# A change to a kernel

A Trainium2 kernel in raw Bass. Each change is traced through the code before it is run; then its result is given, and at the end why.

## The inputs

From the reference program:

~~~python
kernel_name = 'mk_conv_seq_d4_conv_nhwc768_r4_56dfe1'
~~~

The reference program's inputs, by name, type and shape:

~~~text
x: float32 [8, 16, 16, 192]
L0_conv_n1_w: float32 [192]
L0_conv_n1_b: float32 [192]
L0_conv_qkv_w: float32 [192, 576]
L0_conv_qkv_b: float32 [576]
L0_conv_proj_w: float32 [192, 192]
L0_conv_proj_b: float32 [192]
L0_conv_rel_pos_h: float32 [27, 16]
L0_conv_rel_pos_w: float32 [27, 16]
L0_conv_n2_w: float32 [192]
L0_conv_n2_b: float32 [192]
L0_conv_lin1_w: float32 [192, 768]
L0_conv_lin1_b: float32 [768]
L0_conv_lin2_w: float32 [768, 192]
L0_conv_lin2_b: float32 [192]
L1_conv_ln1_g: float32 [192]
L1_conv_ln1_b: float32 [192]
L1_conv_qkv_w: float32 [192, 576]
L1_conv_qkv_b: float32 [576]
L1_conv_proj_w: float32 [192, 192]
L1_conv_proj_b: float32 [192]
L1_conv_rel_pos_h: float32 [27, 16]
L1_conv_rel_pos_w: float32 [27, 16]
L1_conv_ln2_g: float32 [192]
L1_conv_ln2_b: float32 [192]
L1_conv_mlp_w1: float32 [192, 768]
L1_conv_mlp_b1: float32 [768]
L1_conv_mlp_w2: float32 [768, 192]
L1_conv_mlp_b2: float32 [192]
L2_conv_w1r: float32 [8, 24, 24]
L2_conv_w1i: float32 [8, 24, 24]
L2_conv_b1r: float32 [8, 24]
L2_conv_b1i: float32 [8, 24]
L2_conv_w2r: float32 [8, 24, 24]
L2_conv_w2i: float32 [8, 24, 24]
L2_conv_b2r: float32 [8, 24]
L2_conv_b2i: float32 [8, 24]
L3_conv_w1: float32 [2, 8, 24, 24]
L3_conv_b1: float32 [2, 8, 24]
L3_conv_w2: float32 [2, 8, 24, 24]
L3_conv_b2: float32 [2, 8, 24]
~~~

## The kernel

This version passes the check below. Parts that the changes do not touch are left out, as marked.

~~~python
import concourse.bass as bass
from concourse import mybir
from contextlib import ExitStack
F32 = mybir.dt.float32
F32R = mybir.dt.float32r
BF16 = mybir.dt.bfloat16
ALU = mybir.AluOpType
ACT = mybir.ActivationFunctionType
AX = mybir.AxisListType
B, HH, WW, C = 8, 16, 16, 192
PAIRS = B // 2
WS = 14
NH, HD = 12, 16
HALF = WS // 2 * WS
WIN = WS * WS
CUT = 2 * (HH * WW - WIN)
TOK = 2 * HH * WW
TILES = 5
SIZE = [HALF] * 4 + [CUT]
START = [HALF * t for t in range(5)]
KEYS = [HALF] * 4 + [CUT + 1]
G = C // 96
HG = NH // G
KSLOT = 4 * HD
RW = 2 * WS
QSLOT = KSLOT + 2 * RW
RT = 2 * WS - 1
UROW = 2 * RT * NH
MLP = 4 * C
MC = MLP // 128
QSCALE = HD ** -0.5
EPS = [1e-5, 1e-6]
BIG = -1.0e30
QUAD = 4
QUADS = NH // QUAD
CK = CUT + 2
CLASSES = 128
FREQ = HH * (WW // 2 + 1)
FC = FREQ // 2
LAMBDA = 0.01
FWD = [1.0 / 16, 1.0]
INV = [1.0 / 16, 1.0 / 256]
def unit_order():
    order = []
    for k in range(2 * QUADS):
        heads = [(k // QUADS, QUAD * (k % QUADS) + e) for e in range(QUAD)]
        cut = [(None, 2 * k - 2), (None, 2 * k - 1)] if 1 <= k <= QUADS else []
        order += heads[:1] + cut[:1] + heads[1:2] + cut[1:] + heads[2:]
    return order
SEQ = unit_order()
STEPS = len(SEQ)
SLOTS = [(j, part) for j, (a, _) in enumerate(SEQ) for part in (("full",) if a is not None else ("pad", "cut"))]
S_BANKS = (0, 1, 6, 7)
OUT_BANKS = (4, 5)
def slot(j, part):
    return SLOTS.index((j, part))
def quad(j):
    a, h = SEQ[j]
    if a is not None:
        k = QUADS * a + h // QUAD
        return k % 2, h % QUAD == 0, h % QUAD == QUAD - 1
    return h // 2 % 2, h % 2 == 0, h % 2 == 1
OUT_UNITS = [j for j in range(STEPS) if quad(j)[2]]
def free_output(j):
    mine = [n for n, u in enumerate(OUT_UNITS) if u < j and quad(u)[0] == quad(j)[0]]
    return mine[-1] + 1 if mine else 0
def build(nc, d):
    with ExitStack() as ctx:
        def sb(name, shape):
            return ctx.enter_context(nc.sbuf_tensor(name, shape, F32))
        def sem(name):
            return ctx.enter_context(nc.semaphore(name))
        bank = [ctx.enter_context(nc.psum_tensor(f"bank{i}", [128, 512], F32)) for i in range(8)]
# ... lines 74 to 80 left out
def attention_loop(nc, d, bank, setup, preset, weights, ident, half_pow):
    with ExitStack() as ctx:
        def sb(name, shape, dtype=F32):
            return ctx.enter_context(nc.sbuf_tensor(name, shape, dtype))
        def sem(name):
            return ctx.enter_context(nc.semaphore(name))
# ... lines 87 to 94 left out
        affine = [sb(f"affine{l}", [96, 4, G]) for l in range(2)]
        q_class = sb("q_class", [CLASSES, CUT], BF16)
        cut_mask = sb("cut_mask", [CLASSES, 2 * CK], BF16)
        pad_mask = sb("pad_mask", [CLASSES, 2 * WIN], BF16)
        pad_keys = sb("pad_keys", [QSLOT, WIN], F32R)
        x_in = sb("x_in", [128, TILES, C])
# ... lines 101 to 113 left out
        QT = 3
# ... lines 115 to 126 left out
        PS = 4
# ... lines 128 to 135 left out
        names = ("x_loaded moments_ready rstd_ready veps_ready xn_ready xT_done xT_lo xT_hi q_done q_copied "
                 "qT_done qT_lo qT_hi dist_done dist_lo dist_hi dist_stored kv_done kv_hi kv_lo kT_done k_even "
                 "k_odd q_hi q_placed rel_placed qaug_done qaug_act qaug_dve scores_done max_ready exp_done "
                 "inv_ready probs_ready probsT_done probsT_hi probsT_lo pv_done oT_ready proj_done base_ready "
                 "mid_ready midb_ready up_done gelu_done down_done out_ready stored order_dve").split()
        S = {n: sem(n) for n in names}
        rel_loaded = [sem(f"rel_loaded{t}") for t in range(TILES)]
        PER = dict(moments_ready=10, veps_ready=10, rstd_ready=10, xn_ready=10, xT_done=2, xT_lo=2, xT_hi=2,
                   q_done=5, q_copied=5, qT_done=1, qT_lo=1, qT_hi=1, dist_done=10, dist_lo=5, dist_hi=5,
                   dist_stored=80, kv_done=5, kv_hi=5, kv_lo=5, kT_done=10, k_even=10, k_odd=10, q_hi=5, q_placed=5,
                   rel_placed=5, qaug_done=15, qaug_act=8, qaug_dve=7, scores_done=len(SLOTS), max_ready=STEPS,
                   exp_done=STEPS, inv_ready=STEPS, probs_ready=STEPS, probsT_done=STEPS, probsT_hi=STEPS,
                   probsT_lo=STEPS, pv_done=STEPS, oT_ready=len(OUT_UNITS), proj_done=5, base_ready=1, mid_ready=5,
                   midb_ready=1, up_done=6, gelu_done=6, down_done=5, out_ready=5, order_dve=39)
        block = ctx.enter_context(nc.Block())
        def need(eng, name, n, k):
            eng.wait_ge(S[name], n * PER[name] + k)
        def v_parts(t):
            v = v_pad[0:KEYS[t], t, :, :].rearrange("p h s -> p (h s)")
            return [bass.AP(v.tensor, v.offset + HD * z, [v.ap[0], [QUAD * 128, QUADS], [128 + 32, QUAD], [1, HD]])
                    for z in range(2)]
        SETUP = 16 * (13 * 2 + 5)
        @block.sync
        def _(sp):
            def load(dst, src):
                sp.dma_start(dst, src).then_inc(setup, 16)
            def load_x(i):
                sp.dma_start(x_in[0:HALF, 0:4, :],
                             d["x"][i, 0:4 * HALF, :].rearrange("(t n) c -> n t c", t=4)).then_inc(S["x_loaded"], 16)
                sp.dma_start(x_in[0:CUT, 4, :], d["x"][i, 4 * HALF:TOK, :]).then_inc(S["x_loaded"], 16)
            load_x(0)
            load(ident[:, :], d["ident"])
            load(stage[:, 0:CUT], d["q_class"])
            load(stage[:, CUT:CUT + 2 * CK], d["cut_mask"])
            load(stage[:, CUT + 2 * CK:CUT + 2 * CK + 2 * WIN], d["pad_mask"])
            load(stage[KSLOT:QSLOT, 1024:1024 + TOK + 2], d["onehot"])
            for l in range(2):
# ... lines 173 to 186 left out
            U, UO = d["dist"].tensor, UROW * TOK
            def gather(t, l, part, dims, first, at, count):
                src = bass.AP(U, l * UO + first, dims + [[1, WS * NH]])
                sp.dma_start(rel[at:at + count, t, part * WS * NH:(part + 1) * WS * NH], src)\
                    .then_inc(rel_loaded[t], 16)
            with sp.Fori(0, PAIRS) as i:
                for l in range(2):
# ... lines 194 to 200 left out
                    R, D = UROW, NH
# ... lines 202 to 237 left out
        def _(pool):
# ... lines 239 to 251 left out
            def rsqrt(n, l, k):
                for t in range(TILES):
                    c = 5 * (k - 1) + t + 1
                    need(pool, "moments_ready", n, c)
                    g.tensor_tensor(veps[:, t:t + 1], moments[:, t, 1:2], eps[:, l, 0:1], ALU.add)\
                        .then_inc(S["veps_ready"], 1)
                    need(pool, "veps_ready", n, c)
                    g.tensor_tensor(rstd[:, t:t + 1], veps[:, t:t + 1], half_pow[:, 0:1], ALU.pow)\
                        .then_inc(S["rstd_ready"], 1)
            def normalise(n, j):
                need(pool, "inv_ready", n, j + 1)
                rows, k, m, step = (HALF, 2, WIN, WIN) if SEQ[j][0] is not None else (CUT, 2, CUT + 1, CK)
                p = probs[0:rows, j % PS, 0:k * step].rearrange("p (k m) -> p k m", k=k)[:, :, 0:m]
                g.tensor_tensor(p, p, inv_sum[0:rows, j % PS, 0:k].unsqueeze(2).to_broadcast([rows, k, m]),
                                ALU.mult).then_inc(S["probs_ready"], 1)
            def add_bias(dst, src, b):
                g.tensor_tensor(dst[0:HALF, 0:4, :], src[0:HALF, 0:4, :],
                                b[0:HALF, :].unsqueeze(1).to_broadcast([HALF, 4, C]), ALU.add)
                return g.tensor_tensor(dst[0:CUT, 4, :], src[0:CUT, 4, :], b[0:CUT, :], ALU.add)
# ... lines 271 to 285 left out
            with pool.Fori(0, PAIRS) as i:
                for l in range(2):
# ... lines 288 to 293 left out
                    for t in range(TILES):
                        place_q(n, t)
                    for j in range(STEPS):
                        normalise(n, j)
                    rsqrt(n, l, 2)
# ... lines 299 to 301 left out
        def _(dve):
# ... lines 303 to 308 left out
            dve.wait_ge(preset, PRESETS)
            v.tensor_copy(q_class[:, :], stage[:, 0:CUT]).then_inc(weights, 1)
            v.tensor_copy(cut_mask[:, :], stage[:, CUT:CUT + 2 * CK]).then_inc(weights, 1)
            v.tensor_copy(pad_mask[:, :], stage[:, CUT + 2 * CK:CUT + 2 * CK + 2 * WIN]).then_inc(weights, 1)
            hot = stage[KSLOT:QSLOT, 1024:1024 + TOK + 2]
            v.tensor_copy(pad_keys[KSLOT:QSLOT, :], hot[:, 0:WIN]).then_inc(weights, 1)
# ... lines 315 to 318 left out
            def after(n, ins):
                chain[0] += 1
                ins.then_inc(S["order_dve"], 1)
                need(dve, "order_dve", n, chain[0])
# ... lines 323 to 335 left out
            def normal(n, src, k, t):
                need(dve, "moments_ready", n, 5 * (k - 1) + t + 1)
                need(dve, "rstd_ready", n, 5 * (k - 1) + t + 1)
                v.tensor_scalar(xn[0:SIZE[t], t, :], src[0:SIZE[t], t, :], moments[0:SIZE[t], t, 0:1],
                                rstd[0:SIZE[t], t:t + 1], ALU.subtract, ALU.mult).then_inc(S["xn_ready"], 1)
            def attend(n, j):
                a, h = SEQ[j]
                sl = j % PS
                if a is not None:
                    k = slot(j, "full")
                    need(dve, "scores_done", n, k + 1)
                    v.tensor_reduce(neg_max[0:HALF, sl, 0:2], bank[S_BANKS[k % 4]][0:HALF, 0:2 * WIN]
                                    .rearrange("p (r m) -> p r m", r=2), AX.X, ALU.max,
                                    negate=True).then_inc(S["max_ready"], 1)
                    return
                k = slot(j, "pad")
                need(dve, "scores_done", n, k + 1)
                v.tensor_reduce(neg_pad[:, :], bank[S_BANKS[k % 4]][0:CUT, 0:2 * WIN]
                                .rearrange("p (r m) -> p r m", r=2), AX.X, ALU.max, negate=True)
                k = slot(j, "cut")
                need(dve, "scores_done", n, k + 1)
                s = bank[S_BANKS[k % 4]][0:CUT, 0:2 * CK].rearrange("p (e m) -> p e m", e=2)
                after(n, v.tensor_reduce(neg_real[:, :], s[:, :, 0:CUT], AX.X, ALU.max, negate=True))
                after(n, v.tensor_tensor(neg_pad[:, :], neg_pad[:, :], s[:, :, CUT], ALU.subtract))
                after(n, v.tensor_tensor(neg_max[0:CUT, sl, :], neg_real[:, :], neg_pad[:, :], ALU.min))
                v.tensor_tensor(pad_bias[:, sl, :], s[:, :, CUT], neg_max[0:CUT, sl, :], ALU.add)\
                    .then_inc(S["max_ready"], 1)
            def invert(n, j):
                sl = j % PS
                need(dve, "exp_done", n, j + 1)
                rows = HALF if SEQ[j][0] is not None else CUT
                if SEQ[j][0] is None:
                    mass = probs[0:CUT, sl, 0:2 * CK].rearrange("p (e m) -> p e m", e=2)[:, :, CUT]
                    after(n, v.tensor_tensor(row_sum[0:CUT, sl, :], row_sum[0:CUT, sl, :], mass, ALU.add))
                v.reciprocal(inv_sum[0:rows, sl, :], row_sum[0:rows, sl, :]).then_inc(S["inv_ready"], 1)
            def probsT_low(n, j):
                need(dve, "probsT_hi", n, j + 1)
                rows, m = (HALF, 4 * HALF) if SEQ[j][0] is not None else (CUT + 1, 2 * CUT)
                v.tensor_tensor(probsT[0:rows, j % 2, 1, 0:m], bank[2 + j % 2][0:rows, 0:m],
                                probsT[0:rows, j % 2, 0, 0:m].bitcast(F32), ALU.subtract)\
                    .then_inc(S["probsT_lo"], 1)
            def copy_odd(n, t):
                for b in range(2):
                    need(dve, "kT_done", n, 2 * t + b + 1)
                    v.tensor_copy(k_aug[0:KSLOT, 6 * b + 1:6 * b + 6:2, START[t]:START[t] + KEYS[t]],
                                  bank[6 + b][KSLOT:128, 0:3 * KEYS[t]].rearrange("p (k m) -> p k m", k=3))\
                        .then_inc(S["k_odd"], 1)
            def place_rel(n, t):
                dve.wait_ge(rel_loaded[t], n * (32 if t < 4 else 192) + (32 if t < 4 else 192))
                if t >= QT:
                    need(dve, "qaug_done", n, 3 * (t - QT) + 3)
                q = q_tok[0:SIZE[t], t % QT, :].rearrange("p (h s) -> p h s", s=QSLOT)
                src = rel[0:SIZE[t], t, :].rearrange("p (r h) -> p h r", h=NH)
                after(n, v.tensor_copy(q[:, :, KSLOT:KSLOT + RW], src))
                v.tensor_tensor(q[:, :, KSLOT + RW:QSLOT], src, q[:, :, KSLOT:KSLOT + RW].bitcast(F32), ALU.subtract)\
                    .then_inc(S["rel_placed"], 1)
            def copy_qaug(n, t):
                for b in range(3):
                    c = 3 * t + b
                    if c % 2:
                        need(dve, "qaug_done", n, c + 1)
                        v.tensor_copy(q_aug[:, 4 * b:4 * b + 4, START[t]:START[t] + SIZE[t]],
                                      bank[4 + c % 4][0:QSLOT, 0:4 * SIZE[t]].rearrange("p (k m) -> p k m", k=4))\
                            .then_inc(S["qaug_dve"], 1)
            with dve.Fori(0, PAIRS) as i:
                for l in range(2):
# ... lines 402 to 411 left out
                    v.tensor_copy(qT[:, 0, :], bank[0][0:96, :]).then_inc(S["qT_lo"], 1)
                    for t in range(TILES):
                        need(dve, "dist_done", n, 2 * t + 1)
                        v.tensor_copy(dist[0:SIZE[t], t, :].rearrange("p (r h) -> p r h", h=NH)[:, :, 0:HG],
                                      bank[2 + 2 * t % 4][0:SIZE[t], 0:2 * RT * HG]
                                      .rearrange("p (r h) -> p r h", h=HG)).then_inc(S["dist_lo"], 1)
                    for t in range(TILES):
                        need(dve, "kv_hi", n, t + 1)
                        k = k_tok[0:KEYS[t], t % 2, :].rearrange("p (h d z c) -> p h d z c", d=2, z=2, c=HD)
                        src = bank[t % 2][0:KEYS[t], 0:C].rearrange("p (h c) -> p h c", c=HD)
                        wide = [KEYS[t], NH, 2, HD]
                        v.tensor_tensor(k[:, :, :, 1, :], src.unsqueeze(2).to_broadcast(wide),
                                        k[:, :, :, 0, :].bitcast(F32), ALU.subtract)
                        hi, lo = v_parts(t)
                        v.tensor_tensor(lo, bank[t % 2][0:KEYS[t], C:2 * C].rearrange("p (q e c) -> p q e c", e=QUAD, c=HD),
                                        hi.bitcast(F32), ALU.subtract).then_inc(S["kv_lo"], 1)
                        if t >= 1:
                            copy_odd(n, t - 1)
                    copy_odd(n, TILES - 1)
                    for t in range(TILES):
                        if t >= QT:
                            copy_qaug(n, t - QT)
                        place_rel(n, t)
                    for t in range(TILES - QT, TILES):
                        copy_qaug(n, t)
                    for j in range(STEPS + 3):
                        if j < STEPS:
                            attend(n, j)
                        if 1 <= j <= STEPS:
                            invert(n, j - 1)
                        if j >= 3:
                            probsT_low(n, j - 3)
                    def add_attention(t):
                        need(dve, "proj_done", n, t + 1)
                        v.tensor_tensor(x_mid[l][0:SIZE[t], t, :], bank[2 + t % 2][0:SIZE[t], 0:C],
                                        x_mid[l][0:SIZE[t], t, :], ALU.add).then_inc(S["mid_ready"], 1)
                    need(dve, "base_ready", n, 1)
                    residual_norm(n, x_mid[l], 2, ("mid_ready", n), add_attention)
                    need(dve, "xT_done", n, 2)
                    v.tensor_scalar(xT[0:96, 0, 0:TOK], bank[0][0:96, :], affine[l][:, 2, 0:1], affine[l][:, 3, 0:1],
                                    ALU.mult, ALU.add).then_inc(S["xT_lo"], 1)
                    need(dve, "midb_ready", n, 1)
                    def add_mlp(t):
                        need(dve, "down_done", n, t + 1)
                        v.tensor_tensor(x_mid[l][0:SIZE[t], t, :], bank[2 + t % 4][0:SIZE[t], 0:C],
                                        x_mid[l][0:SIZE[t], t, :], ALU.add).then_inc(S["out_ready"], 1)
                    assert chain[0] == PER["order_dve"], chain[0]
                    if l == 0:
                        chain[0] = 0
                        residual_norm(n + 1, x_mid[0], 1, ("out_ready", n), add_mlp)
                    else:
                        for t in range(TILES):
                            add_mlp(t)
                        need(dve, "out_ready", n, 5)
        @block.scalar
        def _(act):
            s = nc.scalar
            act.wait_ge(setup, SETUP)
            act.wait_ge(preset, PRESETS)
            act.wait_ge(weights, WEIGHTS)
            def exps(n, j):
                a, h = SEQ[j]
                sl = j % PS
                need(act, "max_ready", n, j + 1)
                if j >= PS:
                    need(act, "probsT_done", n, j - PS + 1)
                if a is not None:
                    b = bank[S_BANKS[slot(j, "full") % 4]]
                    for r in range(2):
                        last = s.activation(probs[0:HALF, sl, r * WIN:(r + 1) * WIN], b[0:HALF, r * WIN:(r + 1) * WIN],
                                            ACT.Exp, bias=neg_max[0:HALF, sl, r:r + 1],
                                            accum_out=row_sum[0:HALF, sl, r:r + 1])
                else:
                    b = bank[S_BANKS[slot(j, "cut") % 4]]
                    for e in range(2):
                        s.activation(probs[0:CUT, sl, e * CK:e * CK + CUT], b[0:CUT, e * CK:e * CK + CUT], ACT.Exp,
                                     bias=neg_max[0:CUT, sl, e:e + 1], accum_out=row_sum[0:CUT, sl, e:e + 1])
                    for e in range(2):
                        b = bank[S_BANKS[slot(j, "pad") % 4]][0:CUT, WIN * e:WIN * e + WIN]
                        last = s.activation(b, b, ACT.Exp, bias=pad_bias[:, sl, e:e + 1],
                                            accum_out=probs[0:CUT, sl, e * CK + CUT:e * CK + CUT + 1])
                last.then_inc(S["exp_done"], 1)
            def copy_even(n, t):
                for b in range(2):
                    need(act, "kT_done", n, 2 * t + b + 1)
                    s.activation(k_aug[0:KSLOT, 6 * b:6 * b + 5:2, START[t]:START[t] + KEYS[t]],
                                 bank[6 + b][0:KSLOT, 0:3 * KEYS[t]].rearrange("p (k m) -> p k m", k=3),
                                 ACT.Copy).then_inc(S["k_even"], 1)
            def probsT_high(n, j):
                need(act, "probsT_done", n, j + 1)
                if j >= 2:
                    need(act, "pv_done", n, j - 1)
                rows, m = (HALF, 4 * HALF) if SEQ[j][0] is not None else (CUT + 1, 2 * CUT)
                s.activation(probsT[0:rows, j % 2, 0, 0:m], bank[2 + j % 2][0:rows, 0:m], ACT.Copy)\
                    .then_inc(S["probsT_hi"], 1)
            def copy_oT(n, j):
                need(act, "pv_done", n, j + 1)
                a, h = SEQ[j]
                b = bank[OUT_BANKS[quad(j)[0]]]
                if a is not None:
                    s.activation(oT[:, h // QUAD, WIN * a:WIN * a + WIN], b[:, 0:WIN], ACT.Copy)\
                        .then_inc(S["oT_ready"], 1)
                else:
                    s.activation(oT[:, h // 2, 4 * HALF:TOK], b[:, 0:CUT], ACT.Copy).then_inc(S["oT_ready"], 1)
            with act.Fori(0, PAIRS) as i:
                for l in range(2):
                    n = 2 * i + l
                    need(act, "xT_done", n, 1)
                    s.activation(xT[0:96, 1, 0:TOK], bank[1][0:96, :], ACT.Identity, bias=affine[l][:, 1, 1:2],
                                 scale=affine[l][:, 0, 1:2]).then_inc(S["xT_hi"], 1)
                    for t in range(TILES):
                        need(act, "q_done", n, t + 1)
                        s.activation(q_flat[0:SIZE[t], t, :], bank[4 + t % 2][0:SIZE[t], 0:C], ACT.Copy)\
                            .then_inc(S["q_copied"], 1)
                    need(act, "qT_done", n, 1)
                    s.activation(qT[:, 1, :], bank[1][0:96, :], ACT.Copy).then_inc(S["qT_hi"], 1)
                    for t in range(TILES):
                        need(act, "dist_done", n, 2 * t + 2)
                        s.activation(dist[0:SIZE[t], t, :].rearrange("p (r h) -> p r h", h=NH)[:, :, HG:NH],
                                     bank[2 + (2 * t + 1) % 4][0:SIZE[t], 0:2 * RT * HG]
                                     .rearrange("p (r h) -> p r h", h=HG), ACT.Copy).then_inc(S["dist_hi"], 1)
                    for t in range(TILES):
                        need(act, "kv_done", n, t + 1)
                        if t >= 2:
                            need(act, "kT_done", n, 2 * t - 2)
                        k = k_tok[0:KEYS[t], t % 2, :].rearrange("p (h d z c) -> p h d z c", d=2, z=2, c=HD)
                        src = bank[t % 2][0:KEYS[t], 0:C].rearrange("p (h c) -> p h c", c=HD)
                        s.activation(k[:, :, :, 0, :], src.unsqueeze(2).to_broadcast([KEYS[t], NH, 2, HD]), ACT.Copy)
                        s.activation(v_parts(t)[0], bank[t % 2][0:KEYS[t], C:2 * C]
                                     .rearrange("p (q e c) -> p q e c", e=QUAD, c=HD), ACT.Copy)\
                            .then_inc(S["kv_hi"], 1)
                        if t >= 1:
                            copy_even(n, t - 1)
                    copy_even(n, TILES - 1)
                    for c in range(0, 3 * TILES, 2):
                        t, b = c // 3, c % 3
                        need(act, "qaug_done", n, c + 1)
                        s.activation(q_aug[:, 4 * b:4 * b + 4, START[t]:START[t] + SIZE[t]],
                                     bank[4 + c % 4][0:QSLOT, 0:4 * SIZE[t]].rearrange("p (k m) -> p k m", k=4),
                                     ACT.Copy).then_inc(S["qaug_act"], 1)
                    for j in range(STEPS + 5):
                        if 3 <= j < STEPS + 3:
                            probsT_high(n, j - 3)
                        if j - 5 in OUT_UNITS:
                            copy_oT(n, j - 5)
                        if j < STEPS:
                            exps(n, j)
                    need(act, "xT_done", n, 2)
                    s.activation(xT[0:96, 1, 0:TOK], bank[1][0:96, :], ACT.Identity, bias=affine[l][:, 3, 1:2],
                                 scale=affine[l][:, 2, 1:2]).then_inc(S["xT_hi"], 1)
                    for f in range(MC):
                        need(act, "up_done", n, f + 1)
                        s.activation(hidden[:, f, :], bank[4 + f % 4][:, :], ACT.Gelu, bias=b_up[l][:, f:f + 1])\
                            .then_inc(S["gelu_done"], 1)
        @block.tensor
        def _(pe):
            t_ = nc.tensor
            pe.wait_ge(setup, SETUP)
            pe.wait_ge(preset, PRESETS)
            pe.wait_ge(weights, WEIGHTS)
            def transpose_xn(n, k):
                for t in range(TILES):
                    need(pe, "xn_ready", n, 5 * (k - 1) + t + 1)
                    for gg in range(G):
                        last = t_.transpose(bank[gg][0:96, START[t]:START[t] + SIZE[t]],
                                            xn[0:SIZE[t], t, 96 * gg:96 * gg + 96], ident[0:SIZE[t], 0:SIZE[t]])
                last.then_inc(S["xT_done"], 1)
                need(pe, "xT_lo", n, k)
                need(pe, "xT_hi", n, k)
            def scores(n, k):
                j, part = SLOTS[k]
                a, h = SEQ[j]
                b = bank[S_BANKS[k % 4]]
                if k >= 4:
                    need(pe, "exp_done", n, SLOTS[k - 4][0] + 1)
                if part == "full":
                    for r in range(2):
                        last = t_.matmul(b[0:HALF, r * WIN:(r + 1) * WIN],
                                         q_aug[:, h, START[2 * a + r]:START[2 * a + r] + HALF],
                                         k_aug[:, h, WIN * a:WIN * a + WIN], start=True, stop=True)
                else:
                    m, keys, mask = (CK, None, cut_mask) if part == "cut" else (WIN, pad_keys, pad_mask)
                    t_.matmul(b[0:CUT, 0:2 * m], q_class[:, :], mask[:, :], start=True, stop=False)
                    for e in range(2):
                        hh = 2 * h + e
                        key = k_aug[:, hh, 4 * HALF:TOK + 2] if keys is None else keys[:, :]
                        last = t_.matmul(b[0:CUT, e * m:(e + 1) * m], q_aug[:, hh, 4 * HALF:TOK], key,
                                         start=False, stop=(e == 1))
                last.then_inc(S["scores_done"], 1)
            def transpose_probs(n, j):
                need(pe, "probs_ready", n, j + 1)
                if j >= 2:
                    need(pe, "probsT_lo", n, j - 1)
                o = bank[2 + j % 2]
                if SEQ[j][0] is not None:
                    for kk in range(2):
                        for r in range(2):
                            last = t_.transpose(o[0:HALF, (2 * kk + r) * HALF:(2 * kk + r + 1) * HALF],
                                                probs[0:HALF, j % PS, r * WIN + kk * HALF:r * WIN + (kk + 1) * HALF],
                                                ident[0:HALF, 0:HALF])
                else:
                    for e in range(2):
                        last = t_.transpose(o[0:CUT + 1, e * CUT:(e + 1) * CUT],
                                            probs[0:CUT, j % PS, e * CK:e * CK + CUT + 1], ident[0:CUT, 0:CUT])
                last.then_inc(S["probsT_done"], 1)
            def values(n, j):
                a, h = SEQ[j]
                b, opens, closes = quad(j)
                b = bank[OUT_BANKS[b]]
                need(pe, "probsT_lo", n, j + 1)
                if opens and free_output(j):
                    need(pe, "oT_ready", n, free_output(j))
                if a is not None:
                    for kk in range(2):
                        for z in range(2):
                            last = t_.matmul(b[:, 0:WIN], v_pad[0:HALF, 2 * a + kk, h, :],
                                             probsT[0:HALF, j % 2, z, kk * WIN:(kk + 1) * WIN],
                                             start=(opens and kk == 0 and z == 0), stop=(closes and kk == 1 and z == 1))
                else:
                    for e in range(2):
                        for z in range(2):
                            last = t_.matmul(b[:, 0:CUT], v_pad[0:CUT + 1, 4, 2 * h + e, :],
                                             probsT[0:CUT + 1, j % 2, z, e * CUT:(e + 1) * CUT],
                                             start=(opens and e == 0 and z == 0),
                                             stop=(closes and e == 1 and z == 1))
                last.then_inc(S["pv_done"], 1)
            with pe.Fori(0, PAIRS) as i:
                for l in range(2):
                    n = 2 * i + l
                    transpose_xn(n, 1)
                    for t in range(TILES):
                        if t >= 2:
                            need(pe, "q_copied", n, t - 1)
                        for gg in range(G):
                            rows = 97 - gg
                            last = t_.matmul(bank[4 + t % 2][0:SIZE[t], 0:C],
                                             xT[0:rows, gg, START[t]:START[t] + SIZE[t]],
                                             w_qkv[l][0:rows, gg, 0:C], start=(gg == 0), stop=(gg == 1))
                        last.then_inc(S["q_done"], 1)
                    for t in range(TILES):
                        need(pe, "q_copied", n, t + 1)
                        for gg in range(G):
                            last = t_.transpose(bank[gg][0:96, START[t]:START[t] + SIZE[t]],
                                                q_flat[0:SIZE[t], t, 96 * gg:96 * gg + 96],
                                                ident[0:SIZE[t], 0:SIZE[t]])
                    last.then_inc(S["qT_done"], 1)
                    need(pe, "qT_lo", n, 1)
                    need(pe, "qT_hi", n, 1)
                    for t in range(TILES):
                        for gg in range(G):
                            if t >= 2:
                                need(pe, ["dist_lo", "dist_hi"][gg], n, t - 1)
                            t_.matmul(bank[2 + (2 * t + gg) % 4][0:SIZE[t], 0:2 * RT * HG],
                                      qT[:, gg, START[t]:START[t] + SIZE[t]], w_rel[l][:, :], start=True, stop=True)\
                                .then_inc(S["dist_done"], 1)
                    def transpose_k(t):
                        need(pe, "kv_lo", n, t + 1)
                        for b in range(2):
                            if t >= 1:
                                need(pe, "k_even", n, 2 * t + b - 1)
                                need(pe, "k_odd", n, 2 * t + b - 1)
                            for p in range(3):
                                last = t_.transpose(bank[6 + b][:, p * KEYS[t]:(p + 1) * KEYS[t]],
                                                    k_tok[0:KEYS[t], t % 2, 128 * (3 * b + p):128 * (3 * b + p) + 128]
                                                    .bitcast(F32), ident[0:KEYS[t], 0:KEYS[t]])
                            last.then_inc(S["kT_done"], 1)
                    for t in range(TILES):
                        if t >= 2:
                            need(pe, "kv_lo", n, t - 1)
                        for gg in range(G):
                            rows = 97 - gg
                            last = t_.matmul(bank[t % 2][0:KEYS[t], 0:2 * C],
                                             xT[0:rows, gg, START[t]:START[t] + KEYS[t]],
                                             w_qkv[l][0:rows, gg, C:3 * C], start=(gg == 0), stop=(gg == 1))
                        last.then_inc(S["kv_done"], 1)
                        if t >= 1:
                            transpose_k(t - 1)
                    transpose_k(TILES - 1)
                    need(pe, "k_even", n, 10)
                    need(pe, "k_odd", n, 10)
                    for c in range(3 * TILES):
                        t, b = c // 3, c % 3
                        need(pe, "rel_placed", n, t + 1)
                        need(pe, "q_placed", n, t + 1)
                        if c >= 4:
                            need(pe, ["qaug_act", "qaug_dve"][c % 2], n, (c - 4) // 2 + 1)
                        for e in range(4):
                            at = (4 * b + e) * QSLOT
                            last = t_.transpose(bank[4 + c % 4][0:QSLOT, e * SIZE[t]:(e + 1) * SIZE[t]],
                                                q_tok[0:SIZE[t], t % QT, at:at + QSLOT].bitcast(F32),
                                                ident[0:SIZE[t], 0:SIZE[t]])
                        last.then_inc(S["qaug_done"], 1)
                    need(pe, "qaug_act", n, 8)
                    need(pe, "qaug_dve", n, 7)
                    need(pe, "dist_lo", n, 5)
                    need(pe, "dist_hi", n, 5)
                    k = 0
                    for j in range(STEPS + 4):
                        while k < len(SLOTS) and SLOTS[k][0] == j:
                            scores(n, k)
                            k += 1
                        if 3 <= j < STEPS + 3:
                            transpose_probs(n, j - 3)
                        if j >= 4:
                            values(n, j - 4)
                    need(pe, "oT_ready", n, len(OUT_UNITS))
                    for t in range(TILES):
                        if t >= 2:
                            need(pe, "mid_ready", n, t - 1)
                        for gg in range(QUADS):
                            last = t_.matmul(bank[2 + t % 2][0:SIZE[t], 0:C], oT[:, gg, START[t]:START[t] + SIZE[t]],
                                             w_proj[l][:, gg, :], start=(gg == 0), stop=(gg == QUADS - 1))
                        last.then_inc(S["proj_done"], 1)
                    transpose_xn(n, 2)
                    for f in range(MC):
                        if f >= 4:
                            need(pe, "gelu_done", n, f - 3)
                        for gg in range(G):
                            last = t_.matmul(bank[4 + f % 4][:, :], w_up[l][:, gg, 128 * f:128 * f + 128],
                                             xT[0:96, gg, 0:TOK], start=(gg == 0), stop=(gg == 1))
                        last.then_inc(S["up_done"], 1)
                    for t in range(TILES):
                        if t >= 4:
                            need(pe, "out_ready", n, t - 3)
                        for f in range(MC):
                            if t == 0:
                                need(pe, "gelu_done", n, f + 1)
                            last = t_.matmul(bank[2 + t % 4][0:SIZE[t], 0:C], hidden[:, f, START[t]:START[t] + SIZE[t]],
                                             w_down[l][:, f, :], start=(f == 0), stop=(f == MC - 1))
                        last.then_inc(S["down_done"], 1)
PRESETS = 4 + 2 + 4
WEIGHTS = 4 + 5
def fourier_loop(nc, d, bank):
    with ExitStack() as ctx:
        def sb(name, shape):
            return ctx.enter_context(nc.sbuf_tensor(name, shape, F32))
        def sem(name):
            return ctx.enter_context(nc.semaphore(name))
        fwd = sb("fwd", [128, 2, 2 * FREQ])
        inv = sb("inv", [FC, 4, 2 * 128])
        w1 = [sb(f"w1_{l}", [96, G, 3, 96]) for l in range(2)]
        w2 = [sb(f"w2_{l}", [97, G, 3, 96]) for l in range(2)]
        b1 = [sb(f"b1_{l}", [96, 2, G]) for l in range(2)]
        y_in = sb("y_in", [128, 4, C])
        y_mid = sb("y_mid", [128, 4, C])
        y_out = sb("y_out", [128, 4, C])
        xf = sb("xf", [96, G, 2, 2, FREQ])
        o1 = sb("o1", [97, G, 2, 2, FREQ])
        seed = sb("f_seed", [1, 1])
        clamp = sb("clamp", [FC, 4, G * 2 * 96])
        o2 = sb("o2", [FC, 4, 2, C])
        setup = sem("f_setup")
        preset = sem("f_preset")
        names = ("f_loaded fwd_done xf_a xf_b mix1_done relu_done mix2_done clamped o2_ready inv_done y_ready "
                 "f_stored").split()
        S = {n: sem(n) for n in names}
        PER = dict(fwd_done=4, xf_a=2, xf_b=2, mix1_done=4, relu_done=4, mix2_done=4, clamped=4, o2_ready=4,
                   inv_done=4, y_ready=4)
        SETUP = 16 * (2 + 2 * 10)
        def need(eng, name, n, k):
            eng.wait_ge(S[name], n * PER[name] + k)
        block = ctx.enter_context(nc.Block())
        @block.sync
        def _(sp):
            def load(dst, src):
                sp.dma_start(dst, src).then_inc(setup, 16)
            sp.dma_start(y_in[:, :, :], d["mid"][0:2].rearrange("a h w c -> (a h w) c")
                         .rearrange("(t p) c -> p t c", p=128)).then_inc(S["f_loaded"], 16)
            load(fwd[:, :, :], d["fwd"].rearrange("(k p) f -> p k f", p=128))
            load(inv[:, :, :], d["inv"].rearrange("(k p) t -> p k t", p=FC))
            for l in range(2):
                for r in range(2):
                    load(w1[l][:, :, r, :], d["fw1"][l, r].rearrange("g p e -> p g e"))
                    load(w2[l][0:96, :, 1 + r, :], d["fw2"][l, r].rearrange("g p e -> p g e"))
                    load(b1[l][:, r, :], d["fb1"][l, r])
                load(w2[l][96:97, :, 1, :], d["fb2"][l, 0:1].rearrange("o (g e) -> o g e", g=G))
                load(w2[l][96:97, :, 2, :], d["fb2"][l, 1:2].rearrange("o (g e) -> o g e", g=G))
                load(w1[l][:, :, 2, :], d["fw1"][l, 1].rearrange("g p e -> p g e"))
                load(w2[l][0:96, :, 0, :], d["fw2"][l, 1].rearrange("g p e -> p g e"))
            sp.dma_start(seed[:, :], d["ident"][0:1, 0:1]).then_inc(S["f_stored"], 16)
            def store(i):
                need(sp, "y_ready", 2 * i + 1, 4)
                sp.dma_start(d["out"][bass.ds(2 * i, 2)].rearrange("a h w c -> (a h w) c")
                             .rearrange("(t p) c -> p t c", p=128), y_out[:, :, :]).then_inc(S["f_stored"], 16)
            with sp.Fori(0, PAIRS - 1) as i:
                need(sp, "y_ready", 2 * i, 4)
                sp.dma_start(y_in[:, :, :], d["mid"][bass.ds(2 * i + 2, 2)].rearrange("a h w c -> (a h w) c")
                             .rearrange("(t p) c -> p t c", p=128)).then_inc(S["f_loaded"], 16)
                store(i)
            store(PAIRS - 1)
            sp.wait_ge(S["f_stored"], 16 + 16 * PAIRS)
            sp.wait_ge(S["f_loaded"], 16 * PAIRS)
        @block.gpsimd
        def _(pool):
            pool.wait_ge(setup, SETUP)
            for l in range(2):
                nc.gpsimd.tensor_scalar(w1[l][:, :, 2, :], w1[l][:, :, 2, :], -1.0, None, ALU.mult)\
                    .then_inc(preset, 1)
                nc.gpsimd.tensor_scalar(w2[l][0:96, :, 0, :], w2[l][0:96, :, 0, :], -1.0, None, ALU.mult)\
                    .then_inc(preset, 1)
        def xf_view(gg, a):
            return xf[:, gg, :, a, :]
        @block.vector
        def _(dve):
            v = nc.vector
            v.memset(o1[96:97, :, :, :, :], 1.0).then_inc(preset, 1)
            dve.wait_ge(preset, 5)
            with dve.Fori(0, PAIRS) as i:
                for l in range(2):
                    n = 2 * i + l
                    for gg in range(G):
                        need(dve, "fwd_done", n, 2 * gg + 1)
                        v.tensor_scalar(xf_view(gg, 0), bank[2 * gg][0:96, 0:2 * FREQ]
                                        .rearrange("p (r f) -> p r f", r=2), FWD[l], None, ALU.mult)\
                            .then_inc(S["xf_a"], 1)
                    for k in range(4):
                        need(dve, "mix2_done", n, k + 1)
                        v.tensor_scalar(clamp[:, k, :], bank[k][0:FC, 0:4 * 96], -LAMBDA, LAMBDA, ALU.max, ALU.min)\
                            .then_inc(S["clamped"], 1)
                        need(dve, "clamped", n, k + 1)
                        v.tensor_tensor(o2[:, k, :, :].rearrange("p r (g e) -> p g r e", g=G),
                                        bank[k][0:FC, 0:4 * 96].rearrange("p (g r e) -> p g r e", g=G, r=2),
                                        clamp[:, k, :].rearrange("p (g r e) -> p g r e", g=G, r=2), ALU.subtract)\
                            .then_inc(S["o2_ready"], 1)
                    if l == 1:
                        dve.wait_ge(S["f_stored"], 16 * i + 16)
                    src, dst = (y_in, y_mid) if l == 0 else (y_mid, y_out)
                    for t in range(4):
                        need(dve, "inv_done", n, t + 1)
                        v.scalar_tensor_tensor(out=dst[:, t, :], in0=bank[4 + t][:, 0:C], scalar=INV[l],
                                               in1=src[:, t, :], op0=ALU.mult, op1=ALU.add)\
                            .then_inc(S["y_ready"], 1)
        @block.scalar
        def _(act):
            s = nc.scalar
            act.wait_ge(preset, 5)
            with act.Fori(0, PAIRS) as i:
                for l in range(2):
                    n = 2 * i + l
                    for gg in range(G):
                        need(act, "fwd_done", n, 2 * gg + 2)
                        s.activation(xf_view(gg, 1), bank[2 * gg + 1][0:96, 0:2 * FREQ]
                                     .rearrange("p (r f) -> p r f", r=2), ACT.Copy, scale=FWD[l])\
                            .then_inc(S["xf_b"], 1)
                    for k in range(4):
                        gg, r = k // 2, k % 2
                        need(act, "mix1_done", n, k + 1)
                        s.activation(o1[0:96, gg, r, :, :].rearrange("p a f -> p (a f)"),
                                     bank[4 + k][0:96, 0:2 * FREQ], ACT.Relu, bias=b1[l][:, r, gg:gg + 1])\
                            .then_inc(S["relu_done"], 1)
        @block.tensor
        def _(pe):
            t_ = nc.tensor
            pe.wait_ge(preset, 5)
            with pe.Fori(0, PAIRS) as i:
                for l in range(2):
                    n = 2 * i + l
                    if l == 0:
                        pe.wait_ge(S["f_loaded"], 16 * i + 16)
                    else:
                        need(pe, "y_ready", 2 * i, 4)
                    src = y_in if l == 0 else y_mid
                    for gg in range(G):
                        for a in range(2):
                            for k in range(2):
                                last = t_.matmul(bank[2 * gg + a][0:96, 0:2 * FREQ],
                                                 src[:, 2 * a + k, 96 * gg:96 * gg + 96], fwd[:, k, :],
                                                 start=(k == 0), stop=(k == 1))
                            last.then_inc(S["fwd_done"], 1)
                    for gg in range(G):
                        need(pe, "xf_a", n, gg + 1)
                        need(pe, "xf_b", n, gg + 1)
                        for r in range(2):
                            for z in range(2):
                                w = (0 if z == 0 else 2) if r == 0 else (1 if z == 0 else 0)
                                last = t_.matmul(bank[4 + 2 * gg + r][0:96, 0:2 * FREQ], w1[l][:, gg, w, :],
                                                 xf[:, gg, z, :, :].rearrange("p a f -> p (a f)"),
                                                 start=(z == 0), stop=(z == 1))
                            last.then_inc(S["mix1_done"], 1)
                    for a in range(2):
                        for c in range(2):
                            for gg in range(G):
                                if a == 0 and c == 0:
                                    need(pe, "relu_done", n, 2 * gg + 2)
                                lo = a * FREQ + c * FC
                                for z in range(2):
                                    rows = 97 - z
                                    rhs = w2[l][0:rows, gg, 1:3, :] if z == 0 else w2[l][0:96, gg, 0:2, :]
                                    last = t_.matmul(bank[2 * a + c][0:FC, 192 * gg:192 * gg + 192],
                                                     o1[0:rows, gg, z, :, :].rearrange("p a f -> p (a f)")[:, lo:lo + FC],
                                                     rhs.rearrange("p r e -> p (r e)"), start=(z == 0), stop=(z == 1))
                            last.then_inc(S["mix2_done"], 1)
                    for a in range(2):
                        for hf in range(2):
                            need(pe, "o2_ready", n, 2 * a + 2)
                            for c in range(2):
                                for z in range(2):
                                    last = t_.matmul(bank[4 + 2 * a + hf][:, 0:C],
                                                     inv[:, 2 * c + z, 128 * hf:128 * hf + 128], o2[:, 2 * a + c, z, :],
                                                     start=(c == 0 and z == 0), stop=(c == 1 and z == 1))
                            last.then_inc(S["inv_done"], 1)
def kernel(**inputs):
# ... lines 914 to 916 left out
    def get(name):
        return np.asarray(inputs[name])
# ... lines 919 to 928 left out
    def rel_blocks(name):
        out = np.zeros((96, 2, RT, HG), np.float32)
        for axis, part in enumerate("hw"):
            r = get(f"{name}_rel_pos_{part}")[::-1]
            for h in range(HG):
                out[HD * h:HD * h + HD, axis, :, h] = r.T
        return out.reshape(96, 2 * RT * HG)
    def blocks(w):
        out = np.zeros((G, 96, 96), np.float32)
        for b in range(8):
            s = slice(24 * (b % 4), 24 * (b % 4) + 24)
            out[b // 4, s, s] = w[b]
        return out
# ... lines 942 to 950 left out
    classes = np.unique(window)
    q_class = np.zeros((CLASSES, CUT), np.float32)
    q_class[:len(classes)] = classes[:, None] == window[None]
    cut_mask = np.zeros((CLASSES, 2, CK), np.float32)
    cut_mask[:len(classes), :, :CUT] = np.where(classes[:, None] == window[None], 0, BIG)[:, None]
    ky, kx = np.arange(WIN) // WS, np.arange(WIN) % WS
    real_y = ky[None] + WS * (classes // 2 % 2)[:, None] < HH
    real_x = kx[None] + WS * (classes % 2)[:, None] < WW
    pad_mask = np.zeros((CLASSES, 2, WIN), np.float32)
    pad_mask[:len(classes)] = np.where(real_y & real_x, BIG, 0)[:, None]
    cut_mask, pad_mask = cut_mask.reshape(CLASSES, 2 * CK), pad_mask.reshape(CLASSES, 2 * WIN)
    th, tw = np.arange(256) // WW, np.arange(256) % WW
    kh, kw = np.arange(FREQ) // 9, np.arange(FREQ) % 9
# ... lines 964 to 968 left out
    L = ("L0_conv", "L1_conv")
    both = {
        "ln1_w": ("n1_w", "ln1_g"), "ln1_b": ("n1_b", "ln1_b"), "ln2_w": ("n2_w", "ln2_g"), "ln2_b": ("n2_b", "ln2_b"),
        "qkv_w": ("qkv_w",) * 2, "qkv_b": ("qkv_b",) * 2, "proj_w": ("proj_w",) * 2, "proj_b": ("proj_b",) * 2,
        "up_w": ("lin1_w", "mlp_w1"), "up_b": ("lin1_b", "mlp_b1"),
        "down_w": ("lin2_w", "mlp_w2"), "down_b": ("lin2_b", "mlp_b2"),
    }
# ... lines 976 to 991 left out
    arrays["fb1"] = arrays["fb1"].reshape(2, 2, G, 96).transpose(0, 1, 3, 2)
    arrays.update(ident=np.eye(128, dtype=np.float32), onehot=onehot, q_class=q_class, cut_mask=cut_mask, pad_mask=pad_mask,
                  fwd=fwd, inv=inv)
    arrays = {k: np.ascontiguousarray(a) for k, a in arrays.items()}
    nc = bacc.Bacc("TRN2", target_bir_lowering=False, num_devices=1)
    d = {k: nc.dram_tensor(f"in_{k}", a.shape, F32, kind="ExternalInput").ap() for k, a in arrays.items()}
    d["dist"] = nc.dram_tensor("distances", (2, TOK, UROW), F32, kind="Internal").ap()
    d["mid"] = nc.dram_tensor("between_loops", (B, HH, WW, C), F32, kind="Internal").ap()
    d["out"] = nc.dram_tensor("out", (B, HH, WW, C), F32, kind="ExternalOutput").ap()
# ... lines 1001 to 1004 left out
~~~

## The check

Each version is built for the chip and then run in the instruction-level simulator with its race detector on. The run must end, and the outputs must be finite and agree with the reference within bounds. A version can fail by a data race, a semaphore race, a deadlock, NaN or inf, wrong values, a read of memory that it has not written, or a refusal by the build. The simulator fills memory that was never written with NaN and refuses most reads of bytes that still belong to an earlier tile.

## Change 1, to the kernel above

~~~diff
--- before.py
+++ after.py
@@ -714,6 +714,8 @@
                             transpose_probs(n, j - 3)
                         if j >= 4:
                             values(n, j - 4)
+                        for _ in range(4):
+                            if 3 <= j < STEPS + 3: t_.matmul(bank[2 + (j - 3) % 2][0:CUT, 392:512], q_class[:, :], pad_mask[:, 0:120], start=True, stop=True)
                     need(pe, "oT_ready", n, len(OUT_UNITS))
                     for t in range(TILES):
                         if t >= 2:
~~~

### Trace

1. One hunk in the tensor block's unit loop. After `transpose_probs` and `values`, four trips of `t_.matmul(bank[2 + (j - 3) % 2][0:CUT, 392:512], q_class[:, :], pad_mask[:, 0:120], start=True, stop=True)` run when `3 <= j < STEPS + 3`. It touches PSUM banks 2 and 3, and reads `q_class` and `pad_mask`. No semaphore, tag or index elsewhere changes, and the new instructions neither wait nor increment.

2. Numbers. `CUT = 2 * (256 - 196)` = 120, `HALF` = 98, `4 * HALF` = 392, `WIN` = 196. Columns 392:512 are 120 fp32 words, ending exactly at the 2 KiB bank. `STEPS` is 24 heads plus 6 cut units = 30, so j runs 3 to 32.

3. Operand legality. `q_class` is [128, 120] BF16 and `pad_mask` [128, 392] BF16, so K = 128, M = 120, N = 120. Output partitions are 0:120, fp32 in PSUM. `scores` already pairs `q_class[:, :]` with `mask[:, :]` as stationary and moving. Legal.

4. Are the operands written first? DVE's `v.tensor_copy(q_class...)` and `v.tensor_copy(pad_mask...)` each increment `weights`, and the tensor block opens with `pe.wait_ge(weights, WEIGHTS)`. Closed by that wait; nothing printed rewrites them.

5. Do bytes overlap the transposes? A full unit's transposes fill `o[0:98, 0:392]`; a cut unit's fill `o[0:121, 0:240]`. Readers take `0:m` with m = 392 or 240. Columns 392:512 are never read here, so no value is overwritten.

6. Does `start=True` harm an accumulation? It clears the written bits of the whole bank over the quadrants it covers, but not the data. Banks 2 and 3 hold only transposes during this loop; the open groups of `values` are in `OUT_BANKS = (4, 5)` and scores are in 0, 1, 6, 7. The later projection matmuls in banks 2 and 3 open with `start=(gg == 0)` on the same engine. Values are unharmed.

7. Who else touches the bank while the new matmuls run? At j = 3 on PE: `transpose_probs(n, 0)` waits `probs_ready` 1, writes bank 2, and its last transpose does `.then_inc(S["probsT_done"], 1)`. `values` is skipped because j < 4. Then four matmuls write bank 2, partitions 0:120, with no wait before them.

8. On ACT, `probsT_high(n, 0)` does `need(act, "probsT_done", n, 1)` and then reads `bank[2 + j % 2][0:rows, 0:m]`, bank 2, partitions 0:98. That wait is met by the last transpose, which precedes the four matmuls. The read is therefore released while PE is entering them, and nothing makes it wait for them. Conversely, PE waits for nothing from ACT at this point. The two are unordered on the same bank and quadrants 0 to 3.

9. Could `values` close it from j = 4 on? At j = 4 the transposes go to bank 3 (unit 1), then `values(n, 0)` waits `probsT_lo` 1, which concerns bank 2 only. The new matmuls then write bank 3 while `probsT_high(n, 1)` is free to read bank 3 on `probsT_done` 2. DVE's `probsT_low(n, 1)`, released by `probsT_hi` 2, also reads bank 3. The wait is one unit behind the one needed. A middle trip, j = 15: bank 2 for unit 12, `values(n, 11)` waits `probsT_lo` 12, again the other bank. Last trip, j = 32: unit 29, bank 3, `values(n, 28)`; the same gap.

10. Do disjoint columns excuse it? The Trainium skill's PSUM page says a TensorE write and a ScalarE or VectorE read on one bank and one 32-partition quadrant at once collide, even at disjoint columns; the hardware does not arbitrate, and the reader mostly gets wrong data. So column separation closes nothing.

11. Does the earlier code keep PE out while these readers work? `transpose_probs` for j >= 2 does `need(pe, "probsT_lo", n, j - 1)`, so bank 2 is rewritten only after both readers of the unit two back finish. `probsT_low` itself waits for `probsT_hi`. Where `copy_even` and `copy_odd` may read one bank together, they take partitions 0:64 and 64:128, which are different quadrants. The added lines are what breaks the discipline in banks 2 and 3.

12. Deadlock or counts: no increments were added, and every existing wait keeps its source. The added work only delays PE. No NaN path: both operands are written and finite, and the result is unread.

13. Weighing: operands, columns, accumulation bits and semaphores all hold. The fault is the unordered PE write beside ACT's read of the same bank and quadrants, first met at j = 3 of the first layer, bank 2, and repeated at each unit. The forecast is a data race, as a PSUM bank conflict.

Verdict before the run: it fails with a data race (chance of passing: 12 in 100).

### Result

The version failed with a data race.

~~~text
PsumBankConflict: PSUM bank conflict (core 0): Activation READ(bank2) and the earlier PE WRITE(bank2) both use PSUM bank 2, partitions 0-31, and nothing orders them: the earlier instruction is PE instruction #156 and engine Activation is only synchronized with PE instructions through #152.
Prior Instruction I-3502 :  PE Matmult out=[dt.float32@bank2_set+392:[[512, 120], [1, 120]]] in=[dt.bfloat16@pad_mask_set:[[392, 128], [1, 120]], dt.bfloat16@q_class_set:[[120, 128], [1, 120]]] start_tensor_calc=True stop_tensor_calc=True tile_size=(128, 128) tile_position=(0, 0) 
Current Instruction I-2396 : ACT Activation wait:S[probsT_done]>=R[Activation_tmp_2380] out=[dt.float32r@q_tok_set:[[4320, 98], [1, 392]]] in=[dt.float32@bank2_set:[[512, 98], [1, 392]], 0, 1, 0] func=ActivationFunctionType.Copy  update:S[probsT_hi]++1
~~~

## Trying a fix

Step 8 found this: #152 fits the transpose that raises `probsT_done`, #156 the fourth added matmul, and I-2396 is `probsT_high`. One cure is to let the bank-2 writes precede that release yet follow the old readers; ahead of `transpose_probs`, the preceding trip's `values` wait already covers those.

~~~diff
--- before.py
+++ after.py
@@ -711,10 +711,10 @@
                             scores(n, k)
                             k += 1
+                        for _ in range(4):
+                            if 3 <= j < STEPS + 3: t_.matmul(bank[2 + (j - 3) % 2][0:CUT, 392:512], q_class[:, :], pad_mask[:, 0:120], start=True, stop=True)
                         if 3 <= j < STEPS + 3:
                             transpose_probs(n, j - 3)
                         if j >= 4:
                             values(n, j - 4)
-                        for _ in range(4):
-                            if 3 <= j < STEPS + 3: t_.matmul(bank[2 + (j - 3) % 2][0:CUT, 392:512], q_class[:, :], pad_mask[:, 0:120], start=True, stop=True)
                     need(pe, "oT_ready", n, len(OUT_UNITS))
                     for t in range(TILES):
~~~

From j = 5, trip j - 1's `values(n, j - 5)` has waited for `probsT_lo` j - 4, the last reader of this bank. At j = 3 and 4 the `dist_lo` and `dist_hi` waits cover banks 2 and 3. The transposes' increment now follows all four matmuls. No count changes and columns 392:512 stay unread. The remaining risk is how the simulator treats cleared written bits before a transpose, which looks small. Chance of passing: 95 in 100.

The patched version passed the check.

The run confirms that order against bank 2's readers was the fault; the patched version was not run on a chip. The patch cures it and keeps all four matmuls per unit. All it takes away is their overlap with that unit's `probsT_high` and `probsT_low`, which was the fault itself. Moving the `probsT_done` increment from the last transpose to the fourth added matmul would be another place to mend, untried.

## Why change 1 failed

An increment on a TensorE matmul or transpose covers that instruction and those before it, because TensorE matmuls complete in program order. Before the change nothing on PE wrote the bank between that increment and the reads it released.

A chip could be harmed (not run): the PSUM page says a TensorE write at the same time as another engine's read of one bank and quadrant raises an error and mostly corrupts the read, even at disjoint columns.

The trace in hindsight. Steps 7 and 8 decided it. Step 9 rightly showed that the `probsT_lo` wait in `values` concerns the other bank, and step 10 that disjoint columns do not help. In the patched version that same wait, taken one trip earlier, concerns the right bank. The recount agrees: `CUT` 120, columns 392:512, `STEPS` 30, j from 3 to 32, unit 12 in bank 2 at j = 15. The result settles that the check counts a shared bank and quadrant without shared bytes. It names only the ACT read; step 9's DVE read of bank 3 was not separately reported. Step 4 leaned in part on left-out lines, since only four of the nine `weights` increments are printed; it did not decide the run.

To carry over. When a matmul is added after the instruction that increments a completion semaphore, check whether readers released by that semaphore use the same PSUM bank and quadrant, even at other columns, and whether some wait makes the matmul follow those reads.
